# A change to a kernel

A Trainium2 kernel in Tile for eight cores. Each change is traced through the code before it is run; then its result is given, and at the end why.

## The inputs

From the reference program:

~~~python
kernel_name = 'mk_flamingo_gated_d1_seqx_r8_6c934b'
~~~

The reference program's inputs, by name, type and shape, before any split over the cores:

~~~text
x: bfloat16 [16, 128, 256]
ctx_2048: bfloat16 [16, 128, 256]
mask_Bx1x2048_fk1: bfloat16 [16, 1, 256]
g_xattn: bfloat16 [1]
g_ffn: bfloat16 [1]
L0_xattn_Wq: bfloat16 [128, 128]
L0_xattn_bq: bfloat16 [128]
L0_xattn_Wk: bfloat16 [128, 128]
L0_xattn_bk: bfloat16 [128]
L0_xattn_Wv: bfloat16 [128, 128]
L0_xattn_bv: bfloat16 [128]
L0_ffn_W_gate: bfloat16 [16, 256]
L0_ffn_W_qkv: bfloat16 [768, 256]
~~~

## The kernel

This version passes the check below.

~~~python
import math
from concourse import mybir
from concourse.masks import make_identity
F32 = mybir.dt.float32
BF16 = mybir.dt.bfloat16
U32 = mybir.dt.uint32
ALU = mybir.AluOpType
ACTF = mybir.ActivationFunctionType
AX = mybir.AxisListType
ENG = mybir.EngineType
CORES = ("core_a", "core_b", "hbm")
def input_shard_spec():
    return {
        "x": (CORES, None, None),
        "ctx_2048": (CORES, None, None),
        "mask_Bx1x2048_fk1": (CORES, None, None),
    }
def kernel(tc, ins, outs):
    nc = tc.nc
    out = outs[0]
    x, ctx, msk = ins["x"], ins["ctx_2048"], ins["mask_Bx1x2048_fk1"]
    with (
        tc.sbuf_pool(name="const", bufs=1) as cp,
        tc.sbuf_pool(name="work", bufs=2) as wp,
        tc.sbuf_pool(name="probs", bufs=4) as pp,
        tc.psum_pool(name="ps_s", bufs=2) as ps_s,
        tc.psum_pool(name="ps_o", bufs=2) as ps_o,
        tc.psum_pool(name="ps_m", bufs=2) as ps_m,
    ):
        sched = tc.manual_schedule(engines={ENG.PE, ENG.Activation, ENG.DVE, ENG.Pool, ENG.SP})
        sched.__enter__()
        x_sb = cp.tile([128, 2, 256], BF16, name="x_sb")
        c_sb = cp.tile([128, 2, 256], BF16, name="c_sb")
        w3 = cp.tile([128, 3, 128], BF16, name="w3")
        wqkv = cp.tile([128, 6, 256], BF16, name="wqkv")
        wg = cp.tile([16, 256], BF16, name="wg")
        bvrow = cp.tile([1, 128], BF16, name="bvrow")
        cbf = cp.tile([128, 8], BF16, name="cbf")
        ident = cp.tile([128, 128], BF16, name="ident")
        def col(ap):
            return ap.rearrange("(p a) -> p a", a=1)
        with nc.allow_non_contiguous_dma(reason="columns"):
            nc.sync.dma_start(out=x_sb[:, 0, :], in_=x[0])
            nc.scalar.dma_start(out=w3[:, 1, :], in_=ins["L0_xattn_Wk"][:, :])
            nc.scalar.dma_start(out=c_sb[:, 0, :], in_=ctx[0])
            nc.sync.dma_start(out=w3[:, 0, :], in_=ins["L0_xattn_Wq"][:, :])
            nc.sync.dma_start(out=cbf[:, 0:1], in_=col(ins["L0_xattn_bk"][:]))
            nc.sync.dma_start(out=cbf[:, 1:2], in_=col(ins["L0_xattn_bq"][:]))
            nc.scalar.preload_act_table_set("natural_log_exp_and_others")
            nc.sync.dma_start(out=w3[:, 2, :], in_=ins["L0_xattn_Wv"][:, :])
            nc.sync.dma_start(out=cbf[:, 2:6], in_=msk[:, :, :].rearrange("b a (s p) -> p (b a s)", p=128))
            nc.sync.dma_start(out=bvrow[0:1], in_=ins["L0_xattn_bv"][:].rearrange("(a f) -> a f", a=1))
            nc.sync.dma_start(out=c_sb[:, 1, :], in_=ctx[1])
            nc.sync.dma_start(out=x_sb[:, 1, :], in_=x[1])
            nc.sync.dma_start(out=cbf[:, 6:7], in_=col(ins["g_xattn"][:]).to_broadcast([128, 1]))
            nc.sync.dma_start(out=cbf[:, 7:8], in_=col(ins["g_ffn"][:]).to_broadcast([128, 1]))
            nc.sync.dma_start(out=wqkv[:], in_=ins["L0_ffn_W_qkv"][:, :].rearrange("(i p) c -> p i c", p=128))
            nc.sync.dma_start(out=wg[:], in_=ins["L0_ffn_W_gate"][:, :])
        make_identity(nc, ident[:])
        ones = cp.tile([1, 128], BF16, name="ones")
        nc.vector.memset(ones[:], 1.0)
        eps = cp.tile([128, 1], F32, name="eps")
        nc.vector.memset(eps[:], 1e-5)
        half = cp.tile([128, 1], F32, name="half")
        nc.vector.memset(half[:], -0.5)
        mcol = cp.tile([128, 1], BF16, name="mcol")
        nc.vector.memset(mcol[:], 1.0 / 256)
        def band(name, width, n):
            groups = 128 // (width * n)
            sel = cp.tile([128, n, groups], F32, name=name + "_s")
            nc.gpsimd.memset(sel[:], 1.0)
            for base, cm in ((0, 1), (width - 1, -1)):
                nc.gpsimd.affine_select(
                    out=sel[:], in_=sel[:], compare_op=ALU.is_ge, fill=0.0, base=base,
                    pattern=[[-width * cm, n], [-width * n * cm, groups]], channel_multiplier=cm,
                )
            m = cp.tile([128, n], F32, name=name)
            nc.vector.tensor_reduce(out=m[:], in_=sel[:], axis=AX.X, op=ALU.add)
            return m
        jmask = band("jmask", 8, 4)
        vmask = band("vmask", 16, 2)
        neg = cp.tile([128, 128], BF16, name="neg")
        nc.gpsimd.memset(neg[:], 0.0)
        nc.gpsimd.affine_select(
            out=neg[:], in_=neg[:], compare_op=ALU.is_ge, fill=-1.0e30, base=0,
            pattern=[[1, 128]], channel_multiplier=-1,
        )
        iota16 = cp.tile([128, 16], F32, name="iota16")
        nc.gpsimd.iota(iota16[:], pattern=[[1, 16]], base=0, channel_multiplier=0,
                       allow_small_or_imprecise_dtypes=True)
        vsh = [cp.tile([128, 17], BF16, name=f"vsh{b}") for b in range(2)]
        for b in range(2):
            nc.gpsimd.memset(vsh[b][:], 1.0)
        xn = cp.tile([128, 2, 256], BF16, name="xn")
        q_sb = cp.tile([128, 2, 256], BF16, name="q_sb")
        km = cp.tile([128, 4, 2, 256], BF16, name="km")
        vT = cp.tile([128, 2, 2, 16, 9], BF16, name="vT")
        w3T = cp.tile([128, 3, 128], BF16, name="w3T")
        cols = cp.tile([128, 8], F32, name="cols")
        kbias = cp.tile([128, 4], F32, name="kbias")
        gt = cp.tile([128, 2], F32, name="gt")
        tmg = cp.tile([128, 4], F32, name="tmg")
        xt_in = cp.tile([128, 2, 2, 128], BF16, name="xt_in")
        def bn(b):
            st = cp.tile([128, 6], F32, name=f"st{b}")
            mv = cp.tile([128, 2], F32, name=f"mv{b}")
            nc.vector.bn_stats(out=st[:], in_=x_sb[:, b, :])
            nc.vector.bn_aggr(out=mv[:], in_=st[:])
            return mv
        def normed(b, mv, rs):
            nc.vector.tensor_scalar(out=xn[:, b, :], in0=x_sb[:, b, :], scalar1=mv[:, 0:1], scalar2=rs[:],
                                    op0=ALU.subtract, op1=ALU.mult)
        mv0 = bn(0)
        ln0 = cp.tile([128, 1], F32, name="ln0")
        rs0 = cp.tile([128, 1], F32, name="rs0")
        nc.scalar.activation(out=ln0[:], in_=mv0[:, 1:2], func=ACTF.Ln, bias=eps[:])
        nc.scalar.activation(out=rs0[:], in_=ln0[:], func=ACTF.Exp, scale=-0.5)
        pw = ps_m.tile([128, 3, 128], BF16, tag="m", name="pw")
        nc.tensor.transpose(pw[:, 1, :], w3[:, 1, :], ident[:])
        nc.vector.tensor_copy(w3T[:, 1, :], pw[:, 1, :])
        nc.tensor.transpose(pw[:, 0, :], w3[:, 0, :], ident[:])
        nc.vector.tensor_copy(w3T[:, 0, :], pw[:, 0, :])
        pk0 = ps_o.tile([128, 256], F32, tag="o", name="pk0")
        nc.tensor.matmul(pk0[:], lhsT=w3T[:, 1, :], rhs=c_sb[:, 0, :], start=True, stop=True)
        normed(0, mv0, rs0)
        nc.vector.tensor_copy(cols[:, 0:2], cbf[:, 0:2])
        nc.vector.tensor_scalar(out=kbias[:], in0=jmask[:], scalar1=cols[:, 0:1], scalar2=None, op0=ALU.mult)
        pq0 = ps_o.tile([128, 256], F32, tag="o", name="pq0")
        nc.tensor.matmul(pq0[:], lhsT=w3T[:, 0, :], rhs=xn[:, 0, :], start=True, stop=True)
        nc.vector.tensor_scalar(out=km[:, 0, 0, :], in0=pk0[:], scalar1=cols[:, 0:1], scalar2=jmask[:, 0:1],
                                op0=ALU.add, op1=ALU.mult)
        nc.vector.tensor_scalar(out=q_sb[:, 0, :], in0=pq0[:], scalar1=cols[:, 1:2], scalar2=None, op0=ALU.add)
        for j in range(1, 4):
            nc.scalar.activation(out=km[:, j, 0, :], in_=pk0[:], func=ACTF.Identity, bias=kbias[:, j : j + 1],
                                 scale=jmask[:, j : j + 1])
        def v_weights():
            nc.tensor.transpose(pw[:, 2, :], w3[:, 2, :], ident[:])
            nc.vector.tensor_copy(w3T[:, 2, :], pw[:, 2, :])
            nc.vector.tensor_copy(cols[:, 2:8], cbf[:, 2:8])
        def v_project(b):
            pv = ps_m.tile([128, 2, 128], F32, tag="m", name="pv")
            for s in range(2):
                nc.tensor.matmul(pv[:, s, :], lhsT=c_sb[:, b, 128 * s : 128 * s + 128], rhs=w3T[:, 2, :],
                                 start=True, stop=False)
                nc.tensor.matmul(pv[:, s, :], lhsT=ones[0:1, 0:128], rhs=bvrow[0:1, :], start=False, stop=True)
            for s in range(2):
                mc = cols[:, 2 + 2 * b + s : 3 + 2 * b + s]
                nc.vector.tensor_scalar(out=vT[:, b, s, :, 0:8], in0=pv[:, s, :].rearrange("p (h d) -> p h d", d=8),
                                        scalar1=mc, scalar2=None, op0=ALU.mult)
                nc.gpsimd.tensor_copy(vT[:, b, s, :, 8], mc.to_broadcast([128, 16]))
        def gates():
            nc.scalar.activation(out=gt[:], in_=cols[:, 6:8], func=ACTF.Exp, scale=2.0)
            nc.vector.tensor_scalar(out=gt[:], in0=gt[:], scalar1=1.0, scalar2=None, op0=ALU.add)
            nc.vector.reciprocal(gt[:], gt[:])
            nc.vector.tensor_scalar(out=gt[:], in0=gt[:], scalar1=-2.0, scalar2=1.0, op0=ALU.mult, op1=ALU.add)
            nc.vector.tensor_scalar(out=tmg[:], in0=cols[:, 2:6], scalar1=gt[:, 0:1], scalar2=None, op0=ALU.mult)
        rs1 = cp.tile([128, 1], F32, name="rs1")
        def norm1():
            mv1 = bn(1)
            ve = cp.tile([128, 1], F32, name="ve")
            nc.vector.tensor_scalar(out=ve[:], in0=mv1[:, 1:2], scalar1=1e-5, scalar2=None, op0=ALU.add)
            nc.gpsimd.tensor_tensor(out=rs1[:], in0=ve[:], in1=half[:], op=ALU.pow)
            return mv1
        k1 = cp.tile([128, 256], BF16, name="k1")
        def keys1():
            pk = ps_m.tile([128, 256], F32, tag="m", name="pk1")
            nc.tensor.matmul(pk[:], lhsT=w3T[:, 1, :], rhs=c_sb[:, 1, :], start=True, stop=True)
            nc.vector.tensor_scalar(out=k1[:], in0=pk[:], scalar1=cols[:, 0:1], scalar2=None, op0=ALU.add)
            for j in range(4):
                nc.gpsimd.tensor_scalar(out=km[:, j, 1, :], in0=k1[:], scalar1=jmask[:, j : j + 1], scalar2=None,
                                        op0=ALU.mult)
        def queries1(mv1):
            normed(1, mv1, rs1)
            pq = ps_m.tile([128, 256], F32, tag="m", name="pq1")
            nc.tensor.matmul(pq[:], lhsT=w3T[:, 0, :], rhs=xn[:, 1, :], start=True, stop=True)
            nc.vector.tensor_scalar(out=q_sb[:, 1, :], in0=pq[:], scalar1=cols[:, 1:2], scalar2=None, op0=ALU.add)
        def x_transposes():
            pt = ps_m.tile([128, 2, 2, 128], BF16, tag="m", name="ptx")
            for b in range(2):
                for ct in range(2):
                    nc.tensor.transpose(pt[:, b, ct, :], x_sb[:, b, 128 * ct : 128 * ct + 128], ident[:])
            nc.vector.tensor_copy(xt_in[:], pt[:])
        wT = cp.tile([128, 2, 785], BF16, name="wT")
        ws = cp.tile([128, 6], F32, name="ws")
        wgs = cp.tile([16, 1], F32, name="wgs")
        wc = cp.tile([128, 6, 256], BF16, name="wc")
        wgc = cp.tile([16, 256], BF16, name="wgc")
        def fw_sums(a):
            sl = slice(2 * a, 2 * a + 2)
            nc.vector.tensor_reduce(out=ws[:, sl], in_=wqkv[:, sl, :], axis=AX.X, op=ALU.add)
            nc.vector.tensor_scalar(out=ws[:, sl], in0=ws[:, sl], scalar1=-1.0 / 256, scalar2=None, op0=ALU.mult)
            if a == 0:
                nc.vector.tensor_reduce(out=wgs[:], in_=wg[:], axis=AX.X, op=ALU.add)
                nc.vector.tensor_scalar(out=wgs[:], in0=wgs[:], scalar1=-1.0 / 256, scalar2=None, op0=ALU.mult)
        def fw_centre(i):
            nc.vector.tensor_scalar(out=wc[:, i, :], in0=wqkv[:, i, :], scalar1=ws[:, i : i + 1], scalar2=None, op0=ALU.add)
            if i == 0:
                nc.vector.tensor_scalar(out=wgc[:], in0=wg[:], scalar1=wgs[:], scalar2=None, op0=ALU.add)
                nc.vector.memset(wT[:, :, 784:785], 1.0 / 256)
        def fw_transposes(ct):
            pt = ps_m.tile([128, 1024], BF16, tag="m", name="pt")
            for i in range(6):
                nc.tensor.transpose(pt[:, 128 * i : 128 * i + 128], wc[:, i, 128 * ct : 128 * ct + 128], ident[:])
            nc.tensor.transpose(pt[:, 768:784], wgc[:, 128 * ct : 128 * ct + 128], ident[0:16, 0:16])
            nc.vector.tensor_copy(wT[:, ct, 0:256].rearrange("p (f g e) -> p f g e", f=2, g=4),
                                  pt[:, 0:256].rearrange("p (g f e) -> p f g e", f=2, g=4))
            nc.vector.tensor_copy(wT[:, ct, 256:768].rearrange("p (a d h) -> p a d h", a=2, d=16),
                                  pt[:, 256:768].rearrange("p (a h d) -> p a d h", a=2, d=16))
            nc.vector.tensor_copy(wT[:, ct, 768:784], pt[:, 768:784])
        every = [cp.tile([128, 8, 256], BF16, name=f"every{b}") for b in range(2)]
        mine = [cp.tile([128, 256], BF16, name=f"mine{b}") for b in range(2)]
        class Box:
            pass
        units = []
        for b in range(2):
            for pr in range(2):
                for j in range(4):
                    u = Box()
                    u.b, u.pr, u.j = b, pr, j
                    units.append(u)
        po = {}
        at = [cp.tile([128, 2, 16, 8], BF16, name=f"at{b}") for b in range(2)]
        xT = [cp.tile([128, 2, 128], BF16, name=f"xT{b}") for b in range(2)]
        def scores(u):
            u.sc = ps_s.tile([128, 2, 512], F32, tag="s", name="sc")
            for s in range(2):
                for gi in range(2):
                    g = 2 * u.pr + gi
                    nc.tensor.matmul(
                        u.sc[:, gi, 256 * s : 256 * s + 256],
                        lhsT=km[32 * g : 32 * g + 32, u.j, u.b, 128 * s : 128 * s + 128],
                        rhs=q_sb[32 * g : 32 * g + 32, u.b, :], start=True, stop=True,
                    )
        def expo(u):
            u.p = pp.tile([128, 2, 2, 256], BF16, tag="p", name="p")
            nc.scalar.activation(out=u.p[:].rearrange("p g s t -> p (g s t)"),
                                 in_=u.sc[:].rearrange("p g f -> p (g f)"),
                                 func=ACTF.Exp, scale=1.0 / math.sqrt(8.0))
        def values(u):
            if u.j == 0:
                po[u.b, u.pr] = ps_o.tile([128, 2, 8, 9], F32, tag="o", name="po")
            o = po[u.b, u.pr]
            for gi in range(2):
                hl = 4 * gi + u.j
                for tt in range(2):
                    for s in range(2):
                        nc.tensor.matmul(
                            o[:, tt, hl, :], lhsT=u.p[:, gi, s, 128 * tt : 128 * tt + 128],
                            rhs=vT[:, u.b, s, 8 * u.pr + hl, :], start=(s == 0), stop=(s == 1),
                        )
            if u.j == 3:
                rc = wp.tile([128, 2, 8], F32, tag="rc", name="rc")
                hs = slice(8 * u.pr, 8 * u.pr + 8)
                nc.vector.reciprocal(rc[:], o[:, :, :, 8])
                nc.vector.tensor_tensor(out=rc[:], in0=rc[:],
                                        in1=tmg[:, 2 * u.b : 2 * u.b + 2].unsqueeze(2).to_broadcast([128, 2, 8]), op=ALU.mult)
                nc.vector.tensor_tensor(out=at[u.b][:, :, hs, :], in0=o[:, :, :, 0:8],
                                        in1=rc[:].unsqueeze(3).to_broadcast([128, 2, 8, 8]), op=ALU.mult)
                cs = slice(64 * u.pr, 64 * u.pr + 64)
                nc.vector.tensor_tensor(out=xT[u.b][:, :, cs], in0=at[u.b][:, :, hs, :].rearrange("p t h d -> p t (h d)"),
                                        in1=xt_in[:, u.b, :, cs], op=ALU.add)
        ff = [Box(), Box()]
        def f_gate(b):
            f = ff[b]
            sq = cp.tile([128, 2, 128], BF16, name=f"sq{b}")
            if b == 1:
                nc.scalar.activation(out=sq[:], in_=xT[b][:], func=ACTF.Square)
            else:
                nc.gpsimd.tensor_tensor(out=sq[:], in0=xT[b][:], in1=xT[b][:], op=ALU.mult)
            f.pg = ps_m.tile([128, 18], F32, tag="m", name="pg")
            for ct in range(2):
                nc.tensor.matmul(f.pg[:, 0:17], lhsT=xT[b][:, ct, :], rhs=wT[:, ct, 768:785], start=(ct == 0), stop=(ct == 1))
            f.pkv = ps_o.tile([128, 2, 16, 16], F32, tag="o", name="pkv")
            def kv(a):
                for ct in range(2):
                    nc.tensor.matmul(f.pkv[:, a].rearrange("p d h -> p (d h)"), lhsT=xT[b][:, ct, :],
                                     rhs=wT[:, ct, 256 + 256 * a : 512 + 256 * a], start=(ct == 0), stop=(ct == 1))
            kv(0)
            for ct in range(2):
                nc.tensor.matmul(f.pg[:, 17:18], lhsT=sq[:, ct, :], rhs=mcol[:], start=(ct == 0), stop=(ct == 1))
            f.pq = ps_m.tile([128, 256], F32, tag="m", name="pqn")
            for ct in range(2):
                nc.tensor.matmul(f.pq[:], lhsT=xT[b][:, ct, :], rhs=wT[:, ct, 0:256], start=(ct == 0), stop=(ct == 1))
            kv(1)
        def f_pick(b):
            f = ff[b]
            m8 = cp.tile([128, 8], F32, name=f"m8{b}")
            nc.vector.max(out=m8[:], in_=f.pg[:, 0:16])
            i8 = cp.tile([128, 8], U32, name=f"i8{b}")
            nc.vector.max_index(out=i8[:], in_max=m8[:], in_values=f.pg[:, 0:16])
            f.ind = cp.tile([128, 16], BF16, name=f"ind{b}")
            nc.vector.tensor_scalar(out=f.ind[:], in0=iota16[:], scalar1=i8[:, 0:1], scalar2=None, op0=ALU.is_equal)
            st = cp.tile([128, 2], F32, name=f"s2{b}")
            nc.vector.tensor_copy(st[:], f.pg[:, 16:18])
            nv = cp.tile([128, 1], F32, name=f"nv{b}")
            nc.vector.scalar_tensor_tensor(out=nv[:], in0=st[:, 0:1], scalar=st[:, 0:1], in1=st[:, 1:2],
                                           op0=ALU.mult, op1=ALU.subtract)
            ln = cp.tile([128, 1], F32, name=f"lnf{b}")
            f.rs = cp.tile([128, 1], F32, name=f"rsf{b}")
            nc.scalar.activation(out=ln[:], in_=nv[:], func=ACTF.Ln, bias=eps[:], scale=-1.0)
            nc.scalar.activation(out=f.rs[:], in_=ln[:], func=ACTF.Exp, scale=-0.5)
            qn = cp.tile([128, 256], BF16, name=f"qn{b}")
            f.qn = qn
            if b == 1:
                nc.scalar.copy(qn[:], f.pq[:])
            indb = f.ind[:].unsqueeze(1).to_broadcast([128, 16, 16])
            f.indb = indb
            ksel = cp.tile([128, 16, 16], BF16, name=f"ksel{b}")
            ks = cp.tile([128, 16], BF16, name=f"ks{b}")
            nc.vector.tensor_tensor(out=ksel[:], in0=f.pkv[:, 0], in1=indb, op=ALU.mult)
            with nc.allow_low_precision(reason="one nonzero term"):
                nc.vector.tensor_reduce(out=ks[:], in_=ksel[:], axis=AX.X, op=ALU.add)
            ksr = cp.tile([128, 8, 16], BF16, name=f"ksr{b}")
            nc.vector.tensor_copy(ksr[:], ks[:].unsqueeze(1).to_broadcast([128, 8, 16]))
            f.ksr = ksr
            f.dr = cp.tile([128, 128], BF16, name=f"dr{b}")
            nc.vector.tensor_scalar(out=f.dr[:], in0=ident[:], scalar1=f.rs[:], scalar2=None, op0=ALU.mult)
            if b == 0:
                nc.vector.tensor_copy(qn[:], f.pq[:])
            f.m8 = m8
        def f_heads(b):
            f = ff[b]
            pks = ps_m.tile([128, 128], BF16, tag="m", name="pks")
            nc.tensor.transpose(pks[:], f.ksr[:].rearrange("p r d -> p (r d)"), ident[:])
            f.ksT = cp.tile([128, 128], BF16, name=f"ksT{b}")
            nc.vector.tensor_copy(f.ksT[:], pks[:])
            pqT = ps_m.tile([128, 2, 128], F32, tag="m", name="pqT")
            for hf in range(2):
                nc.tensor.matmul(pqT[:, hf, :], lhsT=f.qn[:, 128 * hf : 128 * hf + 128], rhs=f.dr[:], start=True, stop=True)
            f.qT = cp.tile([128, 2, 2, 128], BF16, name=f"qT{b}")
            for v in range(2):
                if b == 1 and v == 1:
                    nc.scalar.activation(out=f.qT[:, v], in_=pqT[:], func=ACTF.Copy, scale=vmask[:, v : v + 1])
                else:
                    nc.vector.tensor_scalar(out=f.qT[:, v], in0=pqT[:], scalar1=vmask[:, v : v + 1], scalar2=None,
                                            op0=ALU.mult)
            f.rs4 = cp.tile([128, 1], F32, name=f"rs4{b}")
            nc.vector.tensor_scalar(out=f.rs4[:], in0=f.rs[:], scalar1=0.25, scalar2=None, op0=ALU.mult)
            f.ng = cp.tile([128, 1], F32, name=f"ng{b}")
            nc.vector.tensor_scalar(out=f.ng[:], in0=f.m8[:, 0:1], scalar1=-1.0, scalar2=f.rs[:], op0=ALU.mult, op1=ALU.mult)
        def f_share(b):
            f = ff[b]
            eg = cp.tile([128, 16], F32, name=f"eg{b}")
            se = cp.tile([128, 1], F32, name=f"se{b}")
            nc.scalar.activation(out=eg[:], in_=f.lg[:], func=ACTF.Exp, bias=f.ng[:], scale=f.rs[:], accum_out=se[:])
            vsel = cp.tile([128, 16, 16], F32, name=f"vsel{b}")
            vs = cp.tile([128, 16], F32, name=f"vs{b}")
            nc.vector.tensor_tensor(out=vsel[:], in0=f.pkv[:, 1], in1=f.indb, op=ALU.mult)
            nc.vector.tensor_reduce(out=vs[:], in_=vsel[:], axis=AX.X, op=ALU.add)
            t1 = cp.tile([128, 1], F32, name=f"t1{b}")
            nc.vector.reciprocal(t1[:], se[:])
            nc.vector.tensor_scalar(out=t1[:], in0=t1[:], scalar1=f.rs[:], scalar2=gt[:, 1:2], op0=ALU.mult, op1=ALU.mult)
            nc.vector.tensor_scalar(out=vsh[b][:, 0:16], in0=vs[:], scalar1=t1[:], scalar2=None, op0=ALU.mult)
        def f_save(b):
            f = ff[b]
            f.lg = cp.tile([128, 16], F32, name=f"lgs{b}")
            nc.vector.tensor_copy(f.lg[:], f.pg[:, 0:16])
        def f_residual(b):
            f = ff[b]
            px = ps_m.tile([128, 256], F32, tag="m", name="px")
            for tt in range(2):
                nc.tensor.matmul(px[:, 128 * tt : 128 * tt + 128], lhsT=at[b][:, tt].rearrange("p h d -> p (h d)"),
                                 rhs=ident[:], start=True, stop=True)
            f.x1 = cp.tile([128, 256], F32, name=f"x1{b}")
            nc.vector.tensor_tensor(out=f.x1[:], in0=px[:], in1=x_sb[:, b, :], op=ALU.add)
        def f_scores(b, u):
            f = ff[b]
            f.sc = ps_s.tile([128, 2, 512], F32, tag="s", name="sf")
            for gi in range(2):
                nc.tensor.matmul(f.sc[:, gi, :], lhsT=ident[:],
                                 rhs=neg[:].unsqueeze(1).to_broadcast([128, 4, 128]), start=True, stop=True)
            for v in range(2):
                for gi in range(2):
                    g = 2 * u + gi
                    nc.tensor.matmul(f.sc[:, gi, 256 * v : 256 * v + 256],
                                     lhsT=f.ksT[32 * g : 32 * g + 32, :],
                                     rhs=f.qT[32 * g : 32 * g + 32, v].rearrange("p a q -> p (a q)"),
                                     start=False, stop=True, skip_group_check=True)
            return f.sc
        def f_exp(b, sc):
            f = ff[b]
            p = pp.tile([128, 2, 2, 2, 128], BF16, tag="p", name="pf")
            nc.scalar.activation(out=p[:].rearrange("p g v a q -> p (g v a q)"),
                                 in_=sc[:].rearrange("p g f -> p (g f)"), func=ACTF.Exp, scale=f.rs4[:])
            return p
        def f_values(b, u, p):
            f = ff[b]
            py = ps_o.tile([128, 8, 17], F32, tag="o", name="py")
            for gi in range(2):
                for hf in range(2):
                    for v in range(2):
                        hl = 4 * gi + 2 * hf + v
                        nc.tensor.matmul(py[:, hl, :], lhsT=p[:, gi, v, hf, :], rhs=vsh[b][:], start=True, stop=True)
            ry = wp.tile([128, 8], F32, tag="ry", name="ry")
            nc.vector.reciprocal(ry[:], py[:, :, 16])
            y = wp.tile([128, 8, 16], F32, tag="y", name="y")
            nc.vector.tensor_tensor(out=y[:], in0=py[:, :, 0:16], in1=ry[:].unsqueeze(2).to_broadcast([128, 8, 16]),
                                    op=ALU.mult)
            cs = slice(128 * u, 128 * u + 128)
            nc.vector.tensor_tensor(out=mine[b][:, cs], in0=f.x1[:, cs], in1=y[:].rearrange("p h d -> p (h d)"), op=ALU.add)
        def gather(b):
            with tc.collective(replica_groups=[list(range(8))], shared_outs=[every[b][:]], sems=1) as cc:
                (recv,) = cc.sems
                inc = cc.remote_dma_broadcast_einops(every[b][:], mine[b][:], remote_sem=recv, repeat="R p f -> S p R f")
                cc.wait_inc(recv, inc, acquire=[every[b][:]])
            nc.sync.dma_start(out=out[:, :, :].rearrange("(r k) p f -> k p r f", k=2)[b], in_=every[b][:])
        box = Box()
        def do_norm1():
            box.mv1 = norm1()
        after = {
            0: [v_weights, lambda: v_project(0), do_norm1],
            1: [keys1],
            2: [gates, lambda: queries1(box.mv1)],
            3: [lambda: v_project(1), x_transposes],
            4: [lambda: fw_sums(0), lambda: fw_sums(1)],
            5: [lambda: fw_sums(2), lambda: fw_centre(0)],
            6: [lambda: fw_centre(1), lambda: fw_centre(2), lambda: fw_centre(3)],
            7: [lambda: fw_centre(4), lambda: fw_centre(5)],
            8: [lambda: fw_transposes(0)],
            9: [lambda: fw_transposes(1)],
            11: [lambda: f_gate(0)],
            12: [lambda: f_save(0), lambda: f_pick(0)],
            13: [lambda: f_heads(0)],
            14: [lambda: f_share(0), lambda: f_residual(0)],
        }
        n = len(units)
        scores(units[0])
        for i in range(n):
            if i + 1 < n:
                scores(units[i + 1])
            expo(units[i])
            if i > 0:
                values(units[i - 1])
            for fn in after.get(i, ()):
                fn()
        s00 = f_scores(0, 0)
        p00 = f_exp(0, s00)
        values(units[n - 1])
        f_gate(1)
        s01 = f_scores(0, 1)
        f_save(1)
        f_pick(1)
        f_heads(1)
        p01 = f_exp(0, s01)
        f_values(0, 0, p00)
        s10 = f_scores(1, 0)
        p10 = f_exp(1, s10)
        s11 = f_scores(1, 1)
        f_share(1)
        f_values(0, 1, p01)
        p11 = f_exp(1, s11)
        f_residual(1)
        f_values(1, 0, p10)
        f_values(1, 1, p11)
        sched.__exit__(None, None, None)
        gather(0)
        gather(1)
~~~

## The check

Each version is built for the chip and then run in the instruction-level simulator with its race detector on. The run must end, and the outputs must be finite and agree with the reference within bounds. A version can fail by a data race, a semaphore race, a deadlock, NaN or inf, wrong values, a read of memory that it has not written, or a refusal by the build. The simulator fills memory that was never written with NaN and refuses most reads of bytes that still belong to an earlier tile. Tile gives a tile its slot at its first write; tiles of one tag take their slots in the order in which the code first writes them, while other ready work may be reordered; a deadlock over slots is found when the kernel is built.

## Change 1, to the kernel above

~~~diff
--- before.py
+++ after.py
@@ -169,8 +169,7 @@
             for j in range(4):
                 nc.gpsimd.tensor_scalar(out=km[:, j, 1, :], in0=k1[:], scalar1=jmask[:, j : j + 1], scalar2=None,
                                         op0=ALU.mult)
-        def queries1(mv1):
-            normed(1, mv1, rs1)
+        def queries1():
             pq = ps_m.tile([128, 256], F32, tag="m", name="pq1")
             nc.tensor.matmul(pq[:], lhsT=w3T[:, 0, :], rhs=xn[:, 1, :], start=True, stop=True)
             nc.vector.tensor_scalar(out=q_sb[:, 1, :], in0=pq[:], scalar1=cols[:, 1:2], scalar2=None, op0=ALU.add)
@@ -260,13 +259,16 @@
                 nc.vector.tensor_tensor(out=xT[u.b][:, :, cs], in0=at[u.b][:, :, hs, :].rearrange("p t h d -> p t (h d)"),
                                         in1=xt_in[:, u.b, :, cs], op=ALU.add)
         ff = [Box(), Box()]
+        def f_square(b):
+            f = ff[b]
+            f.sq = cp.tile([128, 2, 128], BF16, name=f"sq{b}")
+            if b == 1:
+                nc.scalar.activation(out=f.sq[:], in_=xT[b][:], func=ACTF.Square)
+            else:
+                nc.gpsimd.tensor_tensor(out=f.sq[:], in0=xT[b][:], in1=xT[b][:], op=ALU.mult)
         def f_gate(b):
             f = ff[b]
-            sq = cp.tile([128, 2, 128], BF16, name=f"sq{b}")
-            if b == 1:
-                nc.scalar.activation(out=sq[:], in_=xT[b][:], func=ACTF.Square)
-            else:
-                nc.gpsimd.tensor_tensor(out=sq[:], in0=xT[b][:], in1=xT[b][:], op=ALU.mult)
+            sq = f.sq
             f.pg = ps_m.tile([128, 18], F32, tag="m", name="pg")
             for ct in range(2):
                 nc.tensor.matmul(f.pg[:, 0:17], lhsT=xT[b][:, ct, :], rhs=wT[:, ct, 768:785], start=(ct == 0), stop=(ct == 1))
@@ -295,10 +297,14 @@
             nv = cp.tile([128, 1], F32, name=f"nv{b}")
             nc.vector.scalar_tensor_tensor(out=nv[:], in0=st[:, 0:1], scalar=st[:, 0:1], in1=st[:, 1:2],
                                            op0=ALU.mult, op1=ALU.subtract)
-            ln = cp.tile([128, 1], F32, name=f"lnf{b}")
             f.rs = cp.tile([128, 1], F32, name=f"rsf{b}")
-            nc.scalar.activation(out=ln[:], in_=nv[:], func=ACTF.Ln, bias=eps[:], scale=-1.0)
-            nc.scalar.activation(out=f.rs[:], in_=ln[:], func=ACTF.Exp, scale=-0.5)
+            if b == 1:
+                ln = cp.tile([128, 1], F32, name=f"lnf{b}")
+                nc.scalar.activation(out=ln[:], in_=nv[:], func=ACTF.Ln, bias=eps[:], scale=-1.0)
+                nc.scalar.activation(out=f.rs[:], in_=ln[:], func=ACTF.Exp, scale=-0.5)
+            else:
+                nc.vector.tensor_scalar(out=nv[:], in0=nv[:], scalar1=-1.0, scalar2=1e-5, op0=ALU.mult, op1=ALU.add)
+                nc.gpsimd.tensor_tensor(out=f.rs[:], in0=nv[:], in1=half[:], op=ALU.pow)
             qn = cp.tile([128, 256], BF16, name=f"qn{b}")
             f.qn = qn
             if b == 1:
@@ -313,17 +319,19 @@
             ksr = cp.tile([128, 8, 16], BF16, name=f"ksr{b}")
             nc.vector.tensor_copy(ksr[:], ks[:].unsqueeze(1).to_broadcast([128, 8, 16]))
             f.ksr = ksr
+            if b == 0:
+                nc.vector.tensor_copy(qn[:], f.pq[:])
             f.dr = cp.tile([128, 128], BF16, name=f"dr{b}")
             nc.vector.tensor_scalar(out=f.dr[:], in0=ident[:], scalar1=f.rs[:], scalar2=None, op0=ALU.mult)
-            if b == 0:
-                nc.vector.tensor_copy(qn[:], f.pq[:])
             f.m8 = m8
-        def f_heads(b):
+        def f_keys(b):
             f = ff[b]
             pks = ps_m.tile([128, 128], BF16, tag="m", name="pks")
             nc.tensor.transpose(pks[:], f.ksr[:].rearrange("p r d -> p (r d)"), ident[:])
             f.ksT = cp.tile([128, 128], BF16, name=f"ksT{b}")
             nc.vector.tensor_copy(f.ksT[:], pks[:])
+        def f_heads(b):
+            f = ff[b]
             pqT = ps_m.tile([128, 2, 128], F32, tag="m", name="pqT")
             for hf in range(2):
                 nc.tensor.matmul(pqT[:, hf, :], lhsT=f.qn[:, 128 * hf : 128 * hf + 128], rhs=f.dr[:], start=True, stop=True)
@@ -408,20 +416,21 @@
         def do_norm1():
             box.mv1 = norm1()
         after = {
-            0: [v_weights, lambda: v_project(0), do_norm1],
-            1: [keys1],
-            2: [gates, lambda: queries1(box.mv1)],
-            3: [lambda: v_project(1), x_transposes],
+            0: [v_weights, do_norm1],
+            1: [lambda: v_project(0), keys1],
+            2: [lambda: normed(1, box.mv1, rs1), x_transposes, gates],
+            3: [queries1, lambda: v_project(1)],
             4: [lambda: fw_sums(0), lambda: fw_sums(1)],
-            5: [lambda: fw_sums(2), lambda: fw_centre(0)],
-            6: [lambda: fw_centre(1), lambda: fw_centre(2), lambda: fw_centre(3)],
-            7: [lambda: fw_centre(4), lambda: fw_centre(5)],
-            8: [lambda: fw_transposes(0)],
-            9: [lambda: fw_transposes(1)],
-            11: [lambda: f_gate(0)],
-            12: [lambda: f_save(0), lambda: f_pick(0)],
-            13: [lambda: f_heads(0)],
-            14: [lambda: f_share(0), lambda: f_residual(0)],
+            5: [lambda: fw_sums(2)],
+            6: [lambda: fw_centre(0), lambda: fw_centre(1), lambda: fw_centre(2)],
+            7: [lambda: fw_centre(3), lambda: fw_centre(4), lambda: fw_centre(5)],
+            8: [lambda: f_square(0)],
+            9: [lambda: fw_transposes(0)],
+            10: [lambda: fw_transposes(1)],
+            12: [lambda: f_gate(0)],
+            13: [lambda: f_save(0), lambda: f_pick(0)],
+            14: [lambda: f_keys(0)],
+            15: [lambda: f_heads(0)],
         }
         n = len(units)
         scores(units[0])
@@ -436,11 +445,15 @@
         s00 = f_scores(0, 0)
         p00 = f_exp(0, s00)
         values(units[n - 1])
+        f_square(1)
         f_gate(1)
         s01 = f_scores(0, 1)
         f_save(1)
         f_pick(1)
+        f_share(0)
+        f_keys(1)
         f_heads(1)
+        f_residual(0)
         p01 = f_exp(0, s01)
         f_values(0, 0, p00)
         s10 = f_scores(1, 0)
~~~

### Trace

**Step 1. The hunks in order.**
- `queries1()` loses its argument and its `normed(1, mv1, rs1)` call. It touches tag `m` (`pq1`), `xn[:, 1]` and `q_sb[:, 1]`.
- `f_square(b)` is split out of `f_gate`. It writes `f.sq`, which `f_gate` now reads.
- `f_pick`: for b = 0, `f.rs` comes from a DVE multiply-add and a Pool `pow` against `half`. For b = 1 the Ln and Exp remain.
- `f_pick`: the `qn` copy for b = 0 moves ahead of `f.dr`.
- `f_heads` is split into `f_keys` (`pks`, `f.ksT`) and `f_heads` (`pqT`, `f.qT`, `f.rs4`, `f.ng`).
- The `after` table is rearranged: `v_project(0)` goes from 0 to 1, `queries1` from 2 to 3, the weight work moves later, and `f_share(0)` and `f_residual(0)` leave the table.
- Tail: `f_square(1)`, `f_share(0)`, `f_keys(1)` and `f_residual(0)` are inserted.

**Step 2. `queries1` and `normed`.** Is `xn[:, 1, :]` written before the `pq1` matmul? Trip 2 runs `normed(1, box.mv1, rs1)` and trip 3 runs `queries1`. `do_norm1` sets `box.mv1` and writes `rs1` in trip 0. The first reader of `q_sb[:, 1]` is `scores(units[8])`, issued in trip 7. Writers precede readers here.

**Step 3. `f_square`.** `xT[0]` is completed by `values(units[7])`, where u.j = 3, pr = 1 and b = 0. The loop issues `values(units[i - 1])` before the table entries, so unit 7 is done in trip 8, just before `f_square(0)`. For b = 1, `values(units[n - 1])` stands directly before `f_square(1)`. `f.sq` exists under that name before `f_gate(0)` in trip 12 and before `f_gate(1)` in the tail. Both operands of the Pool multiply are in SBUF, so the rule that GpSimd cannot touch PSUM is kept.

**Step 4. The `f.rs` arithmetic for b = 0.** `nv` is `st0*st0 - st1`, the negated variance. Multiplying by -1.0 and adding 1e-5 gives variance plus epsilon, and `half` holds -0.5, so `pow` gives the reciprocal root. `nv`, `half` and `f.rs` are [128, 1] F32 SBUF tiles. The values match the former Ln and Exp path.

**Step 5. `qn`, `f_keys`, `f_heads`.** The `qn` copy reads `f.pq` and writes a tile that only `pqT` reads, so its place relative to `f.dr` does not matter. `f_keys(0)` runs in trip 14 and `f_heads(0)` in trip 15, while `f_scores(0, 0)` reads `f.ksT` and `f.qT` after the loop. `f.rs4` is ready for `f_exp(0, s00)`. These names are all set in time.

**Step 6. The table, `v_project(0)`.** The loop body is `scores(units[i + 1])`, `expo(units[i])`, then `if i > 0: values(units[i - 1])`, and last `for fn in after.get(i, ())`.
- Trip 0: `scores(0)` was issued beforehand; `scores(1)`, `expo(0)`, no `values`, then `v_weights` and `do_norm1`.
- Trip 1: `scores(2)`, `expo(1)`, `values(units[0])`, and only then `v_project(0)` and `keys1`.

`values(units[0])` has b = 0, pr = 0, j = 0. It issues matmuls with `rhs=vT[:, u.b, s, 8 * u.pr + hl, :]`, that is `vT[:, 0, s, 0, :]` and `vT[:, 0, s, 4, :]` for s = 0 and 1.

Who has written those bytes by then? The only writers of `vT` are the `tensor_scalar` into columns 0:8 and the Pool `tensor_copy` into column 8, both inside `v_project`. No memset covers `vT`; the memsets cover `vsh`, `ones`, `sel` and the like. In the former table `v_project(0)` stood in trip 0, ahead of this read.

**Step 7. Could a schedule save the read?** The matmuls of `values(units[0])` precede the `v_project(0)` matmuls in PE code order, and `manual_schedule` names PE among its engines. The Trainium skill's PSUM page says that matmuls start and complete in program order. The `vT` writes into columns 0:8 depend on `pv`, filled by those later matmuls. A dependency tracked in code order makes the write wait for the read, not the reverse. So the read necessarily finds no written data in `vT[:, 0]`. Were the read forced to wait for the write, a cycle through the PE queue would result, but the code order gives it no such dependence.

The consequence would be NaN in `po`, and from there in `at` and `xT`, but the read itself of unwritten bytes is met first.

**Step 8. The rest of the early table.** `x_transposes` in trip 2 writes `xt_in`, and its first reader is `values(units[3])` in trip 4. `gates` in trip 2 writes `tmg` before the same reader. `v_project(1)` in trip 3 precedes `values(units[8])` in trip 9. Only unit 0's values read runs ahead of its source.

**Step 9. Weight transposes.** `fw_centre(0)` moves to trip 6, after `fw_sums(0)` to `fw_sums(2)`. The last `fw_centre` is in trip 7, `fw_transposes` are in trips 9 and 10, and `f_gate(0)` is in trip 12. `wT`, including its column 784, is complete by then.

**Step 10. PSUM tag `o` with the late `f_share(0)`.** Two slots exist. In order: `pkv` for b = 0 is first written in trip 12, `po[1, 1]` in trip 13, and `pkv` for b = 1 in the tail. `pkv0` is now held until `f_share(0)`, which stands behind `f_pick(1)`, a reader of `pkv1`. If `pkv1` had to wait for `pkv0`'s slot, that would be a cycle. But `po[1, 1]` is released by the DVE reads of `values(units[15])` before `f_gate(1)`, so a free slot exists. A strictly rotating allocator would block here; the printed code does not show which is used. This remains a secondary, possible deadlock.

**Step 11. Tag `m` and `vsh[0]`.** The order in the tail is `pg1`, `pqn1`, `pks1`, `pqT1`, then `px` of `f_residual(0)`. `f_save(1)` and `f_pick(1)` free `pg1` and `pqn1` first. `f_share(0)` fills `vsh[0]`, and `f_residual(0)` sets `x1`, before `f_values(0, 0, p00)`. No cycle appears here.

**Step 12. Weighing.** The unwritten read in step 6 is fixed by code order and occurs in trip 1 on every schedule. The slot question in step 10 is only possible, though if present the build would find it before any run. The forecast is a failure by reading `vT[:, 0]` before anything has written it.

Verdict before the run: it reads memory that it has not written, or goes out of bounds (chance of passing: 3 in 100).

### Result

The version read memory that it had not written, or went out of bounds.

~~~text
concourse.bass_interp.WorkerFailure: Worker process crashed during simulation: 1 (exit code 1), 2 (exit code 1), 3 (exit code 1), 4 (exit code 1), 5 (exit code 1), 6 (exit code 1), 7 (exit code 1), 8 (exit code 1)
Worker 1 raised RuntimeError: Attempt to read data for sbuf tensor vT_176 (id: 29) accessed memory that's uninitialized
(The other workers' errors are in this exception's `raised`, and on stderr.)
~~~

## Trying a fix

Step 6 found it: worker 1's uninitialized `vT_176` (id 29) is `vT`, read by `values(units[0])` in trip 1 before `v_project(0)`. Only that entry returns to trip 0, behind `do_norm1`; `keys1` stays. `v_project(1)` in trip 3 already precedes its first reader in trip 9.

~~~diff
--- before.py
+++ after.py
@@ -417,6 +417,6 @@
             box.mv1 = norm1()
         after = {
-            0: [v_weights, do_norm1],
-            1: [lambda: v_project(0), keys1],
+            0: [v_weights, do_norm1, lambda: v_project(0)],
+            1: [keys1],
             2: [lambda: normed(1, box.mv1, rs1), x_transposes, gates],
             3: [queries1, lambda: v_project(1)],
~~~

Trip 0 now writes all nine columns of `vT[:, 0]` before trip 1 reads them; tag `m` keeps its order `pw`, `pv`, `pk1`. The other doubt was a deadlock on tag `o`: `f_pick(1)` reads `pkv1` before `f_share(0)` releases `pkv0`. With slots taken from whichever is free, `po[1, 1]` supplies one; only strict rotation would block. As the build got as far as simulation, that cycle is unlikely. Chance of passing: 92 in 100.

The patched version passed the check.

The run confirms that `v_project(0)` in trip 0 supplies the bytes and that no slot deadlock follows; the patched version was not run on a chip. The patch cures the fault. It gives up the later trip for `v_project(0)`, yet keeps it behind `do_norm1` and leaves the rest of the change. Calling it in trip 1 ahead of `values(units[0])` would also give the order.

## Why change 1 failed

The rule is that the bytes of a tile that a matmul multiplies must be written earlier in code order than that matmul; where their only write stands later, as here, Tile makes that write wait for the read. In the kernel that passed first, `0: [v_weights, lambda: v_project(0), do_norm1]` put the write in trip 0.

A chip would be harmed too: the PE would multiply by whatever SBUF held, giving wrong sums for heads 0 and 4 of batch 0 (not run).

The trace in hindsight. Step 6 decided it, by issuing trips 0 and 1 by hand and listing the writers of `vT`; step 7 closed the escape through reordering.

Step 10 left open a possible slot deadlock in tag `o`, resting on an allocator that is not printed. The first result settles that for the failing version: the error arose during simulation, so the build found no cycle. The patched version keeps `f_share(0)` behind `f_pick(1)` and passes, so the late release of `pkv` for b = 0 does no harm there either. The tail values that steps 4, 5 and 11 argue for were reached only by the patched version's run, which agreed with the reference within bounds.

To carry over. When a producer moves to a later trip of a software-pipelined loop, write out the first trips in issue order, table entries last, and check that the first reader of every tile's bytes still stands behind the writer of those bytes.
